# A change to a kernel

A Trainium2 kernel in raw Bass. Each change is traced through the code before it is run; then its result is given, and at the end why.

## The inputs

From the reference program:

~~~python
kernel_name = 'mk_lm_tower_d1_tok_ids512_r4_940e83'
~~~

The reference program's inputs, by name, type and shape:

~~~text
x: int32 [2, 2048]
L0_tok_embed_table: float32 [8000, 128]
L0_tok_conv_w: float32 [128, 3]
L0_tok_gamma: float32 [128]
L0_tok_beta: float32 [128]
L0_attn_ln1_w: float32 [128]
L0_attn_ln1_b: float32 [128]
L0_attn_in_proj_w: float32 [4, 512, 128]
L0_attn_conv_w: float32 [4, 256, 4]
L0_attn_conv_b: float32 [4, 256]
L0_attn_x_proj_w: float32 [4, 40, 256]
L0_attn_dt_proj_w: float32 [4, 256, 8]
L0_attn_dt_proj_b: float32 [4, 256]
L0_attn_A_log: float32 [4, 256, 16]
L0_attn_D_param: float32 [4, 256]
L0_attn_out_proj_w: float32 [4, 128, 256]
L0_attn_block_norm_w: float32 [4, 128]
L0_attn_norm_f_w: float32 [128]
L0_attn_ln2_w: float32 [128]
L0_attn_ln2_b: float32 [128]
L0_attn_fc1_w: float32 [512, 128]
L0_attn_fc1_b: float32 [512]
L0_attn_fc2_w: float32 [128, 512]
L0_attn_fc2_b: float32 [128]
L0_ffn_Wr: float32 [128, 8]
L0_ffn_br: float32 [8]
L0_ffn_W1: float32 [8, 128, 512]
L0_ffn_b1: float32 [8, 512]
L0_ffn_W2: float32 [8, 512, 128]
L0_ffn_b2: float32 [8, 128]
~~~

## The kernel

This version passes the check below. Parts that the changes do not touch are left out, as marked.

~~~python
from contextlib import ExitStack
import concourse.bass as bass
import numpy as np
from concourse import mybir
F32 = mybir.dt.float32
BF16 = mybir.dt.bfloat16
U32 = mybir.dt.uint32
ALU = mybir.AluOpType
ACT = mybir.ActivationFunctionType
AX = mybir.AxisListType.X
ds = bass.ds
P = 128
TC = 512
BATCH = 2
TOK = 4096
NCH = TOK // TC
CPB = NCH // BATCH
TT = TC // P
NL = 4
HV = 2
NS = 16
KC = 4
KT = 3
R = 8
DI = HV * P
UN = HV * NS
ITEMS = NL * NCH
E = 8
# ... lines 29 to 31 left out
SQRT_HALF = 0.5 ** 0.5
LOG_EXP = "natural_log_exp_and_others"
VEC = {}
_at = 0
for _name, _n in (("tok_w", KT), ("tok_gamma", 1), ("tok_beta", 1), ("ln1_w", 1), ("ln1_b", 1), ("norm_f", 1),
                  ("ln2_w", 1), ("ln2_b", 1), ("fc2_b", 1), ("block_norm", NL), ("fc1_b", HB),
                  ("conv_b", NL * HV), ("dt_b", NL * HV), ("D", NL * HV), ("b1", E * HB),
                  ("A", NL * HV * NS)):
    VEC[_name] = _at
    _at += _n
NVEC = _at
CON = {}
_at = 0
for _name, _n in (("ident", P), ("mean", P), ("center", P), ("pick", 2 * NS), ("keep", ITEMS), ("eps", 1), ("one", 1),
                  ("rank", E)):
    CON[_name] = _at
    _at += _n
# ... lines 49 to 59 stand in the diff
        one_round(k)
def later(k):
    return not isinstance(k, int) or k > 0
def lm_tower(nc, tok, embed, vec, con, win_x, win_z, conv_w, xproj, dtw, outw, fc1, fc2, wr, br, w1, w2, b2, out):
    ctx = ExitStack()
    with ctx:
        def sb(name, shape, dt=F32):
            return ctx.enter_context(nc.sbuf_tensor(name, shape, dt))
        def sem(name):
            return ctx.enter_context(nc.semaphore(name))
        psum = ctx.enter_context(nc.psum_tensor("banks", [P, 8, TC], F32))
        def bank(b):
            return psum[:, b, :]
        h0_d = nc.dram_tensor("h0_scratch", [NCH, P, TC], F32, kind="Internal").ap()
        s_d = nc.dram_tensor("s_scratch", [NCH, P, TC], F32, kind="Internal").ap()
        w_d = nc.dram_tensor("front_scratch", [NL, P, NW], F32, kind="Internal").ap()
        V = sb("V", [P, NVEC])
        Cn = sb("Cn", [P, NCON])
        r = sb("r", [P, NCH, TC])
        ident = Cn[:, CON["ident"]:CON["ident"] + P]
        meanw = Cn[:, CON["mean"]:CON["mean"] + P]
        center = Cn[:, CON["center"]:CON["center"] + P]
        eps = Cn[:, CON["eps"]:CON["eps"] + 1]
        one = Cn[:, CON["one"]:CON["one"] + 1]
        def v(name, k=0):
# ... lines 85 to 92 stand in the diff
        zs = sb("zs", [P, 2, HV, TC])
        stack = sb("stack", [96, 2, TC], BF16)
        pick = sb("pick", [96, 2 * NS, P], BF16)
        wf = sb("wf", [P, NW])
        wo = sb("wo", [P, HV, P])
        hn = sb("hn", [P, KC - 1 + TC])
        h_init = sb("h_init", [P, HV, NS])
        sq = sb("sq", [P, TC])
        lnv = sb("lnv", [P, TC])
        rstd = sb("rstd", [P, TC])
        xd = sb("xd", [P, TC])
        rest = sb("rest", [96, TC])
        mid = sb("mid", [96, TC], BF16)
        ea = sb("ea", [P, HV, TC])
        pos = sb("pos", [P, HV, TC])
        w1p = sb("w1p", [P, HV, TC])
        lg = sb("lg", [P, HV, TC])
        small = sb("small", [P, HV, TC])
        small_pos = sb("small_pos", [P, HV, TC])
        yt = sb("yt", [P, TC])
        yz = sb("yz", [P, HV, TC])
# ... lines 114 to 125 left out
        g_tok = h_ring[:, 0:4, :].rearrange("p (s t) c -> p s (t c)", s=2)[:, :, 0:TT * P]
        idx = sb("idx", [P, TOK // P], U32)
        emb = [h_ring[:, 4 + 2 * s:6 + 2 * s, :].rearrange("p a b -> p (a b)")[:, 0:KT - 1 + TC] for s in range(2)]
        ta = [h_ring[:, 8 + s, :] for s in range(2)]
        tb = [h_ring[:, 10 + s, :] for s in range(2)]
        s_sq = [h_ring[:, 12 + s, :] for s in range(2)]
        s_rs = [h_ring[:, 14 + s, :] for s in range(2)]
        s_ln = [decay[:, s, :] for s in range(2)]
        s_y = [decay[:, 2 + s, :] for s in range(2)]
        s_h0 = [prod[:, s, :] for s in range(2)]
        s_s = [prod[:, 2 + s, :] for s in range(2)]
        wx_all = c_all[:, :, :].rearrange("p a b -> p (a b)")[:, 0:NL * DI].rearrange("p (l d) -> p l d", l=NL)
        cw_all = c_all[:, :, :].rearrange("p a b -> p (a b)")[:, NL * DI:NL * DI * (1 + KC)]
        cw_all = cw_all.rearrange("p (l k d) -> p l k d", l=NL, k=KC)
        with nc.Block() as block:
            @block.sync
            def _(sp):
# ... lines 143 to 147 left out
                for l in range(NL):
                    sp.wait_ge(w_zero, l + 1)
                    sp.dma_start(wf[:, W_Z:W_Z + DI], win_z[:, l, :]).then_inc(w_out, 16)
                    for h in range(HV):
                        for rep in range(3):
                            sp.dma_start(wf[:, W_X + h * P + 32 * rep:W_X + h * P + 32 * rep + 32],
                                         xproj[l, :, h, R:R + 2 * NS]).then_inc(w_out, 16)
                        sp.dma_start(wf[:, W_X + h * P + 96:W_X + h * P + 96 + R], xproj[l, :, h, 0:R]).then_inc(w_out, 16)
                    sp.dma_start(wf[96:96 + R, W_DT:W_DT + DI], dtw[l, :, :]).then_inc(w_out, 16)
                    sp.wait_ge(w_out, (11 * l + 10) * 16)
                    sp.wait_ge(picked, l + 2)
                    sp.dma_start(w_d[l, :, :], wf[:, :]).then_inc(w_out, 16)
# ... lines 160 to 174 left out
            def _(pool):
                pool.memset(hn[:, :], 0.0)
# ... lines 177 to 189 left out
            def _(pe):
                pe.wait_ge(loaded, 32)
                def one_round(k):
                    for s in range(2):
                        pe.wait_ge(gathered[s], (k + 1) * 16 * TT)
                        for t in range(TT):
                            last = pe.transpose(bank(4 * s)[:, t * P:(t + 1) * P], g_tok[:, s, t * P:(t + 1) * P], ident)
                        last.then_inc(q0["turned"][s], 1)
                    for m, (src, ready, count) in enumerate(((ta, "tap2", k + 1), (s_h0, "h0_made", k + 1),
# ... lines 199 to 209 left out
            def _(act):
                act.preload_act_table_set(LOG_EXP)
                act.wait_ge(loaded, 32)
                a_all = V[:, VEC["A"]:VEC["A"] + NL * HV * NS]
                act.activation(a_all, a_all, ACT.Exp).then_inc(picked, 1)
                def one_round(k):
# ... lines 216 to 219 left out
                    for m in (1, 2, 3):
# ... lines 221 to 223 left out
                        for s in range(2):
# ... lines 225 to 227 left out
                            act.activation(s_rs[s], s_ln[s], ACT.Exp, scale=-0.5).then_inc(q0["rst"][s], 1)
# ... lines 229 to 242 left out
            def _(dve):
                dve.wait_ge(loaded, 32)
                pk = Cn[0:96, CON["pick"]:CON["pick"] + 2 * NS]
                dve.tensor_copy(pick[:, :, :], pk.unsqueeze(2).to_broadcast([96, 2 * NS, P]))
                dve.memset(wf[:, W_X:NW], 0.0).then_inc(w_zero, 1)
                dve.wait_ge(picked, 1)
                a_all = V[:, VEC["A"]:VEC["A"] + NL * HV * NS]
                dve.tensor_scalar(a_all, a_all, -1.0, None, ALU.mult)
                dve.wait_ge(folded, 32)
                for l in range(NL):
                    if l:
                        dve.wait_ge(neg_a, l)
                    src = wx_all[:, l, :].unsqueeze(1).to_broadcast([P, KC, DI])
                    dve.tensor_tensor(wf[:, 0:KC * DI].rearrange("p (k d) -> p k d", k=KC), src, cw_all[:, l, :, :],
                                      ALU.mult).then_inc(picked, 1)
# ... lines 258 to 263 left out
                def one_round(k):
# ... lines 265 to 269 left out
                    for s in range(2):
                        dve.wait_ge(q0["emb"][s], k + 1)
                        dve.wait_ge(q0["hist"][s], k + 1)
                        dve.tensor_scalar(ta[s], emb[s][:, 0:TC], v("tok_w", 0), None, ALU.mult)\
                           .then_inc(q0["tap0"][s], 1)
                        dve.wait_ge(q0["tap0"][s], k + 2)
                        dve.scalar_tensor_tensor(tb[s], emb[s][:, 1:1 + TC], v("tok_w", 1), ta[s], ALU.mult, ALU.add)\
                           .then_inc(q0["tap1"][s], 1)
                        dve.wait_ge(q0["tap1"][s], k + 1)
                        dve.scalar_tensor_tensor(ta[s], emb[s][:, 2:2 + TC], v("tok_w", 2), tb[s], ALU.mult, ALU.add)\
                           .then_inc(q0["tap2"][s], 1)
                    for m in (1, 2, 3):
                        for s in range(2):
# ... lines 283 to 286 left out
                            dve.tensor_tensor(s_s[s] if m == 2 else s_y[s], bank(4 * s + 1), s_rs[s], ALU.mult)\
# ... lines 288 to 297 left out
        xs_in = sem("xs_in")
# ... lines 299 to 312 left out
        bank_full = sem("bank_full")
        bank_free = sem("bank_free")
        b_full = sem("b_full")
        decay_in = sem("decay_in")
        c_in = sem("c_in")
        drive_in = sem("drive_in")
        scanned = sem("scanned")
        kept = sem("kept")
        prod_in = sem("prod_in")
        prod_used = sem("prod_used")
        yt_in = sem("yt_in")
        yz_in = sem("yz_in")
        o_full = sem("o_full")
        def col(t, k):
            return t[:, ds(k, 1)] if not isinstance(k, int) else t[:, k:k + 1]
        def par(t, i, h):
            return t[:, i % 2, h, :]
        def par2(t, i):
# ... lines 331 to 341 stand in the diff
                def load(j):
                    l = j // NCH
                    if not isinstance(j, int) or j > 0:
                        sp.wait_ge(bank_full, fill(j - 2, ("dt", 1)) + 1)
                    src = w_d[l, :, :]
                    sp.dma_start(wf[:, :], src).then_inc(front_in, 16)
                def load_out(j):
                    l = j // NCH
                    if not isinstance(j, int) or j > 0:
                        sp.wait_ge(o_full, j)
                    src = outw[l, :, :]
# ... lines 353 to 361 stand in the diff
                    f = fill(i, use)
                    if not isinstance(f, int) or f >= 2:
                        pe.wait_ge(bank_free, f - 1)
                def bring(i, u):
                    g = UN * i + u
                    h, n = (u % UN) // NS, u % NS
# ... lines 368 to 376 stand in the diff
                    take(i, use)
                    if n == 0:
                        pe.wait_ge(stack_in, j + 1)
                    pe.matmul(shared(i, use), pick[:, NS + n, :], par_s(j), start=True, stop=True)\
                      .then_inc(bank_full, 1)
                def add_up(i, u):
                    g, h, n = UN * i + u, u // NS, u % NS
                    if n == 0 and h == 0 and (not isinstance(i, int) or i > 0):
                        pe.wait_ge(yt_in, 2 * i - 1)
# ... lines 386 to 392 stand in the diff
                    for h in range(HV):
                        mm = pe.matmul(bank(Y[1]), wo[:, h, :], yz[:, h, :], start=(h == 0), stop=(h == HV - 1))
# ... lines 395 to 465 stand in the diff
            def _(act):
                def decays(i, u):
                    g, h, n = UN * i + u, (u % UN) // NS, u % NS
# ... lines 469 to 477 stand in the diff
                    if not isinstance(j, int) or j > 0:
                        act.wait_ge(prod_in, UN * (j - 1) + NS + n + 1)
                    act.activation(c_all[:, n, :], shared(i, use), ACT.Copy).then_inc(c_in, 1)
                    act.wait_ge(c_in, NS * j + n + 1)
                    act.sem_inc(bank_free, 1)
                def front(i, step):
                    j = i + 1
                    l = j // NCH
                    if step == "square":
                        act.wait_ge(r_ready, j + 1)
                        act.activation(sq[:, :], chunk(j), ACT.Square).then_inc(squared, 1)
                    elif step == "rstd":
                        act.wait_ge(bank_full, fill(i, ("stat", 0)) + 1)
                        act.activation(lnv[:, :], shared(i, ("stat", 0)), ACT.Ln, bias=eps).then_inc(bank_free, 1)
                        act.wait_ge(bank_free, fill(i, ("stat", 0)) + 1)
                        act.activation(rstd[:, :], lnv[:, :], ACT.Exp, scale=-0.5).then_inc(rstd_in, 1)
                    elif step in ("z0", "z1"):
                        h = int(step[1])
                        act.wait_ge(bank_full, fill(i, ("z", h)) + 1)
                        act.activation(ea[:, h, :], shared(i, ("z", h)), ACT.Copy).then_inc(bank_free, 1)
                    elif step == "silu":
                        if not isinstance(j, int) or j > 1:
                            act.wait_ge(yz_in, 2 * j - 2)
                        for h in range(HV):
                            act.wait_ge(bank_full, fill(i, ("x", h)) + 1)
                            act.activation(par(xs, j, h), shared(i, ("x", h)), ACT.Silu,
                                           bias=col(V, VEC["conv_b"] + l * HV + h)).then_inc(xs_in, 1)
                            act.wait_ge(xs_in, 2 * j + h + 1)
# ... lines 506 to 508 left out
                    elif step == "xd":
                        act.wait_ge(bank_full, fill(i, ("xd", 0)) + 1)
                        act.activation(xd[:, :], shared(i, ("xd", 0)), ACT.Copy).then_inc(xd_in, 1)
                        act.wait_ge(xd_in, j + 1)
                        act.sem_inc(bank_free, 1)
                    elif step in ("dt0", "dt1"):
                        h = int(step[2])
                        act.wait_ge(bank_full, fill(i, ("dt", h)) + 1)
                        if h == 0:
                            act.wait_ge(z_raw, j + 1)
                        dtb = col(V, VEC["dt_b"] + l * HV + h)
                        act.activation(ea[:, h, :], shared(i, ("dt", h)), ACT.Abs, bias=dtb).then_inc(abs_in, 1)
                        act.activation(pos[:, h, :], shared(i, ("dt", h)), ACT.Relu, bias=dtb).then_inc(bank_free, 1)
                    elif step == "exp":
                        act.wait_ge(abs_in, 2 * j + 2)
                        act.activation(ea[:, :, :], ea[:, :, :], ACT.Exp, scale=-1.0).then_inc(exp_in, 1)
                        act.wait_ge(exp_in, j + 1)
                        if not isinstance(j, int) or j > 0:
                            act.wait_ge(delta_in, j)
                        act.activation(small[:, :, :], ea[:, :, :], ACT.Square, scale=SQRT_HALF).then_inc(half_sq, 1)
# ... lines 529 to 555 stand in the diff
                body(ITEMS - 1, False, True)
            @block.vector
            def _(dve):
                def drive(i, u):
                    g, h = UN * i + u, (u % UN) // NS
# ... lines 561 to 570 stand in the diff
                    dve.wait_ge(drive_in, g + 1)
                    if not isinstance(g, int) or g >= NS:
# ... lines 573 to 579 stand in the diff
                    dve.wait_ge(scanned, UN * i + NS * (h + 1))
                    dve.tensor_scalar(h_init[:, h, :], h_ring[:, :, TC - 1:TC].rearrange("p n a -> p (n a)"),
                                      col(Cn, CON["keep"] + j), None, ALU.mult).then_inc(kept, 1)
                def gate(i, h):
                    dve.wait_ge(prod_used, UN * i + NS * (h + 1))
                    dve.scalar_tensor_tensor(yt[:, :], par(xs, i, h), col(V, VEC["D"] + (i // NCH) * HV + h),
                                             bank(Y[h]), ALU.mult, ALU.add).then_inc(yt_in, 1)
                    dve.wait_ge(yt_in, 2 * i + h + 1)
                    if h == 0 and (not isinstance(i, int) or i > 0):
                        dve.wait_ge(o_full, i)
                    dve.tensor_tensor(yz[:, h, :], yt[:, :], par(zs, i, h), ALU.mult).then_inc(yz_in, 1)
                def residual(i):
                    dve.wait_ge(o_full, i + 1)
                    dve.tensor_tensor(chunk(i), chunk(i), bank(Y[1]), ALU.add).then_inc(r_ready, 1)
                def front(i, step):
                    j = i + 1
                    l = j // NCH
                    if step == "hn":
                        if not isinstance(j, int) or j > 0:
                            dve.wait_ge(bank_full, fill(i - 1, ("x", 1)) + 1)
                        dve.tensor_scalar(hn[:, 0:KC - 1], hn[:, TC:TC + KC - 1], col(Cn, CON["keep"] + j), None,
                                          ALU.mult).then_inc(hist_in, 1)
                        dve.wait_ge(hist_in, j + 1)
                        dve.wait_ge(rstd_in, j + 1)
                        dve.scalar_tensor_tensor(hn[:, KC - 1:KC - 1 + TC], chunk(j), col(V, VEC["block_norm"] + l),
                                                 rstd[:, :], ALU.mult, ALU.mult).then_inc(hn_in, 1)
                    elif step == "hi":
                        dve.wait_ge(xd_in, j + 1)
                        dve.tensor_copy(par_s(j, 0, 96), xd[0:96, :]).then_inc(part_in, 1)
                    elif step == "rest":
                        dve.wait_ge(part_in, 3 * j + 1)
                        dve.tensor_tensor(rest[:, :], xd[0:96, :], par_s(j, 0, 96), ALU.subtract).then_inc(part_in, 1)
                    elif step == "mid":
                        dve.wait_ge(part_in, 3 * j + 2)
                        dve.tensor_copy(mid[:, :], rest[:, :]).then_inc(part_in, 1)
                    elif step == "lo":
                        dve.wait_ge(part_in, 3 * j + 3)
                        dve.tensor_copy(par_s(j, 32, 64), mid[32:64, :])
                        dve.tensor_tensor(par_s(j, 64, 96), rest[64:96, :], mid[64:96, :], ALU.subtract)\
                           .then_inc(stack_in, 1)
                    elif step == "plus":
                        dve.wait_ge(exp_in, j + 1)
                        dve.tensor_scalar(w1p[:, :, :], ea[:, :, :], 1.0, None, ALU.add).then_inc(plus_in, 1)
                    elif step == "err":
                        dve.wait_ge(ln_in, j + 1)
                        dve.scalar_tensor_tensor(w1p[:, :, :], w1p[:, :, :], -1.0, ea[:, :, :], ALU.add, ALU.subtract)\
                           .then_inc(err_in, 1)
                    elif step == "diff":
                        dve.wait_ge(base_in, j + 1)
                        dve.tensor_tensor(lg[:, :, :], lg[:, :, :], w1p[:, :, :], ALU.subtract).then_inc(soft, 1)
                    elif step == "choose":
                        dve.wait_ge(soft, 2 * j + 1)
                        dve.scalar_tensor_tensor(lg[:, :, :], ea[:, :, :], SMALL, lg[:, :, :], ALU.is_ge, ALU.mult)\
                           .then_inc(soft, 1)
                    elif step == "delta":
                        dve.wait_ge(soft, 2 * j + 2)
                        dve.tensor_tensor(par2(delta, j), lg[:, :, :], small_pos[:, :, :], ALU.add).then_inc(delta_in, 1)
                    elif step == "du":
                        dve.wait_ge(delta_in, j + 1)
# ... lines 639 to 646 stand in the diff
                            drive(i, u + 1)
                        if u == 0 and not first:
                            keep(i - 1, 1)
                        if u == NS and not last:
                            keep(i, 0)
                        scan(i, u, not last)
                        if u == 5 and not first:
# ... lines 654 to 660 stand in the diff
                                front(i, step)
                for slot in sorted(FRONT):
                    for step in FRONT[slot]:
                        front(-1, step)
                drive(0, 0)
                body(0, True, False)
                with dve.Fori(1, ITEMS - 1) as i:
                    body(i, False, False)
                body(ITEMS - 1, False, True)
                gate(ITEMS - 1, 1)
                residual(ITEMS - 1)
            @block.gpsimd
            def _(pool):
                def weigh(i, u):
                    g, h, n = UN * i + u, u // NS, u % NS
# ... lines 676 to 684 stand in the diff
                        pool.wait_ge(half_sq, j + 1)
                        pool.tensor_tensor(small[:, :, :], ea[:, :, :], small[:, :, :], ALU.subtract)\
                            .then_inc(small_in, 1)
                    elif step == "small_pos":
                        pool.wait_ge(small_in, j + 1)
                        pool.tensor_tensor(small_pos[:, :, :], small[:, :, :], pos[:, :, :], ALU.add)
# ... lines 691 to 697 stand in the diff
                        if not last:
                            for step in FRONT.get(u, []):
                                front(i, step)
                for slot in sorted(FRONT):
                    for step in FRONT[slot]:
                        front(-1, step)
                body(0, False)
                with pool.Fori(1, ITEMS - 1) as i:
                    body(i, False)
                body(ITEMS - 1, True)
        tail(nc, ctx, sem, bank, v, V, Cn, r, ident, meanw, center, eps, h0_d, s_d, fc1, fc2, wr, br, w1, w2, b2, out,
             h_ring, c_all, decay, prod, delta, du, xs, zs, sb)
def tail(nc, ctx, sem, bank, v, V, Cn, r, ident, meanw, center, eps, h0_d, s_d, fc1, fc2, wr, br, w1, w2, b2, out,
         h_ring, c_all, decay, prod, delta, du, xs, zs, sb):
    names = ["s_in", "h0_in", "sqd", "var", "rst", "logd", "cen", "scl", "hid", "hsum", "mlp1", "g_in", "mlp2", "a1", "h1",
             "xn", "out_kept", "rt", "lgt", "mx", "eq", "rk", "rm", "oh", "oht", "ohs", "b2f", "acc0", "th1",
# ... lines 714 to 716 left out
    flat = c_all[:, :, :].rearrange("p a b -> p (a b)")
    w1_s = flat[:, 0:E * HB * P].rearrange("p (e n) -> p e n", e=E)
    w2_s = flat[:, E * HB * P:2 * E * HB * P].rearrange("p (e k o) -> p e k o", e=E, k=HB)
    fc1_s = decay[:, 0, :]
    fc2_s = decay[:, 1, :].rearrange("p (k o) -> p k o", k=HB)
    wr_s = decay[:, 2, 0:E]
    br_s = decay[:, 2, E:2 * E]
    b2_s = decay[0:E, 3, 0:P]
    D = [delta[:, s, :, :] for s in range(2)]
    s_in = [D[s][:, 0, :] for s in range(2)]
    h0_in = [D[s][:, 1, :] for s in range(2)]
    sqb = [du[:, s, 0, :] for s in range(2)]
    lnb = [du[:, s, 1, :] for s in range(2)]
    rsb = [xs[:, s, 0, :] for s in range(2)]
    tmp = [xs[:, s, 1, :] for s in range(2)]
    hsum = [zs[:, s, 0, :] for s in range(2)]
    xn = [zs[:, s, 1, :] for s in range(2)]
    gel = [h_ring[:, 4 * s:4 * s + 4, :] for s in range(2)]
    hid = [h_ring[:, 8 + 4 * s:12 + 4 * s, :] for s in range(2)]
    h1 = [prod[:, s, :] for s in range(2)]
    acc = [prod[:, 2 + s, :] for s in range(2)]
    route = sb("route", [P, 2, 6, TT, E])
    top = sb("top", [P, 2, 2, TT])
    oht = sb("oht", [E, 2, TC])
# ... lines 741 to 749 left out
    with nc.Block() as block:
# ... lines 751 to 775 left out
        def _(pe):
            pe.wait_ge(w_loaded, 7 * 16)
            def one_round(k):
# ... lines 779 to 795 left out
                for s in range(2):
                    for b in range(HB):
                        pe.wait_ge(q["g_in"][s], HB * k + b + 1)
                        mm = pe.matmul(bank(4 * s + 2), fc2_s[:, b, :], gel[s][:, b, :], start=(b == 0),
                                       stop=(b == HB - 1))
                    mm.then_inc(q["mlp2"][s], 1)
# ... lines 802 to 805 left out
                for s in range(2):
                    pe.wait_ge(q["scl"][s], 2 * k + 2)
                    for t in range(TT):
                        mm = pe.matmul(bank(4 * s)[:, t * E:(t + 1) * E], xn[s][:, t * P:(t + 1) * P], wr_s,
                                       start=True, stop=True)
                    mm.then_inc(q["rt"][s], 1)
                for s in range(2):
                    pe.wait_ge(q["oh"][s], k + 1)
                    for t in range(TT):
                        mm = pe.transpose(bank(4 * s + 1)[0:E, t * P:(t + 1) * P], oh[s][:, t, :], ident)
                    mm.then_inc(q["oht"][s], 1)
                for s in range(2):
                    pe.wait_ge(q["ohs"][s], k + 1)
                    for t in range(TT):
                        mm = pe.matmul(bank(4 * s + 2)[:, t * P:(t + 1) * P], oht[:, s, t * P:(t + 1) * P], b2_s,
                                       start=True, stop=True)
                    mm.then_inc(q["b2f"][s], 1)
                for s in range(2):
                    pe.wait_ge(q["ohs"][s], k + 1)
                    for t in range(TT):
                        mm = pe.transpose(bank(4 * s + 1)[:, t * P:(t + 1) * P], h1[s][:, t * P:(t + 1) * P], ident)
                    mm.then_inc(q["th1"][s], 1)
# ... lines 828 to 833 left out
                def down(s, e):
# ... lines 835 to 839 left out
                    for t in range(TT):
                        for b in range(HB):
                            mm = pe.matmul(bank(4 * s + 2)[:, t * P:(t + 1) * P], hid[s][:, b, t * P:(t + 1) * P],
                                           w2_s[:, e, b, :], start=(b == 0), stop=(b == HB - 1))
                    mm.then_inc(q["dn"][s], 1)
# ... lines 845 to 856 left out
        def _(act):
            def one_round(k):
                act.preload_act_table_set(LOG_EXP)
                def rs(m, s):
# ... lines 861 to 863 left out
                    act.activation(rsb[s], lnb[s], ACT.Exp, scale=-0.5).then_inc(q["rst"][s], 1)
                def square(m, s):
# ... lines 866 to 873 left out
                for s in range(2):
                    square(1, s)
# ... lines 876 to 887 left out
                for s in range(2):
                    square(2, s)
# ... lines 890 to 905 left out
        def _(dve):
            dve.wait_ge(w_loaded, 7 * 16)
            def one_round(k):
# ... lines 909 to 911 left out
                def hidden(s):
                    dve.wait_ge(q["rst"][s], 3 * k + 1)
                    dve.scalar_tensor_tensor(tmp[s], chunk(k, s), v("norm_f"), rsb[s], ALU.mult, ALU.mult)\
# ... lines 915 to 919 left out
                def scaled(m, dst):
                    def f(s):
                        dve.wait_ge(q["rst"][s], 3 * k + m + 1)
                        dve.tensor_tensor(dst[s], bank(4 * s + 1), rsb[s], ALU.mult).then_inc(q["scl"][s], 1)
# ... lines 924 to 938 left out
                for s in range(2):
# ... lines 940 to 948 left out
                    dve.tensor_tensor(rk[s], eq[s], rank, ALU.mult).then_inc(q["rk"][s], 1)
# ... lines 950 to 959 left out
                for e in range(E):
                    for s in range(2):
                        dve.wait_ge(q["dn"][s], E * k + e + 1)
                        dve.tensor_tensor(tmp[s].rearrange("p (t c) -> p t c", t=TT),
                                          bank(4 * s + 2).rearrange("p (t c) -> p t c", t=TT),
                                          oh[s][:, :, e:e + 1].to_broadcast([P, TT, P]), ALU.mult)\
# ... lines 966 to 973 left out
def kernel(**inputs):
# ... lines 975 to 980 left out
    vec = np.concatenate([
# ... lines 982 to 985 left out
        a[pre + "A_log"].reshape(NL, HV, P, NS).transpose(2, 0, 1, 3).reshape(P, NL * HV * NS)], axis=1)
    con = np.zeros((P, NCON), np.float32)
    con[:, CON["ident"]:CON["ident"] + P] = np.eye(P)
    con[:, CON["mean"]:CON["mean"] + P] = 1.0 / P
    con[:, CON["center"]:CON["center"] + P] = np.eye(P) - 1.0 / P
    con[:, CON["pick"]:CON["pick"] + 2 * NS] = np.arange(P)[:, None] % (2 * NS) == np.arange(2 * NS)[None, :]
    con[:, CON["keep"]:CON["keep"] + ITEMS] = np.arange(ITEMS)[None, :] % CPB != 0
# ... lines 993 to 996 left out
    arrays = {
# ... lines 998 to 1001 left out
        "win_x": win[:, :, 0:DI],
        "win_z": win[:, :, DI:2 * DI],
        "conv_w": a[pre + "conv_w"].transpose(0, 2, 1),
        "xproj": a[pre + "x_proj_w"].reshape(NL, R + 2 * NS, HV, P).transpose(0, 3, 2, 1),
        "dtw": a[pre + "dt_proj_w"].transpose(0, 2, 1),
        "outw": a[pre + "out_proj_w"].reshape(NL, P, HV, P).transpose(0, 3, 2, 1).reshape(NL, P, HV * P),
# ... lines 1008 to 1022 left out
~~~

## The check

Each version is built for the chip and then run in the instruction-level simulator with its race detector on. The run must end, and the outputs must be finite and agree with the reference within bounds. A version can fail by a data race, a semaphore race, a deadlock, NaN or inf, wrong values, a read of memory that it has not written, or a refusal by the build. The simulator fills memory that was never written with NaN and refuses most reads of bytes that still belong to an earlier tile. The race detector takes semaphore waits and drains, with what follows from them, as order. Queue order serves between TensorE's matmuls and transposes, except in the row-tile case below; on another engine it does not order a compute instruction's write after an earlier compute instruction's read, whatever the distance. It also counts as data races, when nothing orders them, two engines on one PSUM bank and 32-partition quadrant, reads included; two matmuls from different row tiles of one tiling mode into one bank and quadrant; and two Pool instructions in which different Q7 cores both read or both write the same 16 partitions, the cores being counted from each operand's start partition. A wait on an engine's compute instruction covers its earlier compute instructions. Most reads of SBUF or PSUM bytes last written under another tensor's name are refused, padding included.

## Change 1, to the kernel above

~~~diff
--- before.py
+++ after.py
@@ -49,11 +49,19 @@
 NCON = _at
 W_TAP, W_Z, W_X, W_DT = 0, KC * DI, KC * DI + DI, KC * DI + 2 * DI
 NW = W_DT + DI
-BANK_USES = ([("C", n) for n in range(12, NS)]
-             + [("stat", 0), ("z", 0), ("z", 1), ("x", 0), ("x", 1), ("xd", 0), ("dt", 0), ("dt", 1)]
-             + [("C", n) for n in range(12)])
+ND, NP = 4, 8
+NB = 4
+LEAD_B, LEAD_A, LAG = 3, 3, 4
+FILLS = {0: [("C", 8)], 1: [("C", 9), ("stat", 0)], 2: [("C", 10)], 3: [("C", 11)], 4: [("C", 12), ("C", 13)],
+         5: [("C", 14), ("z", 0)], 6: [("C", 15), ("z", 1)], 10: [("x", 0)], 14: [("x", 1)], 17: [("xd", 0)],
+         19: [("dt", 0)], 20: [("dt", 1)]}
+FILLS.update({24 + n: [("C", n)] for n in range(8)})
+BANK_USES = [use for slot in sorted(FILLS) for use in FILLS[slot]]
 BANK_AT = {use: k for k, use in enumerate(BANK_USES)}
 NBU = len(BANK_USES)
+FIRST_USES = [use for use in BANK_USES if use[0] != "C" or use[1] < 8]
+FIRST_AT = {use: k for k, use in enumerate(FIRST_USES)}
+LAST_AT = {use: k for k, use in enumerate([use for use in BANK_USES if use[0] == "C" and use[1] >= 8])}
 def rounds(eng, one_round):
     one_round(0)
     with eng.Fori(1, CPB) as k:
@@ -85,8 +93,8 @@
             return V[:, VEC[name] + k:VEC[name] + k + 1]
         h_ring = sb("h_ring", [P, NS, TC])
         c_all = sb("c_all", [P, NS, TC])
-        decay = sb("decay", [P, 4, TC])
-        prod = sb("prod", [P, 4, TC])
+        decay = sb("decay", [P, ND, TC])
+        prod = sb("prod", [P, NP, TC])
         delta = sb("delta", [P, 2, HV, TC])
         du = sb("du", [P, 2, HV, TC])
         xs = sb("xs", [P, 2, HV, TC])
@@ -331,11 +339,17 @@
             return t[:, i % 2, :, :]
         def chunk(i):
             return r[:, i % NCH, :]
+        def place(i, use):
+            if isinstance(i, int) and i in (-1, ITEMS - 1):
+                return (FIRST_AT if i < 0 else LAST_AT)[use]
+            return BANK_AT[use]
         def fill(i, use):
-            return NBU * i + (NBU - 4) + BANK_AT[use]
+            if isinstance(i, int) and i < 0:
+                return place(i, use)
+            return NBU * i + len(FIRST_USES) + place(i, use)
         def shared(i, use):
-            return bank(6 + BANK_AT[use] % 2)
-        Y, BB, DR = (0, 1), (2, 3), (4, 5)
+            return bank(6 + place(i, use) % 2)
+        Y, BB = (0, 1), (2, 3, 4, 5)
         with nc.Block() as block:
             @block.sync
             def _(sp):
@@ -353,9 +367,11 @@
                     sp.dma_start(wo[:, :, :].rearrange("p h n -> p (h n)"), src).then_inc(out_in, 16)
                 load(0)
                 load_out(0)
-                with sp.Fori(1, ITEMS) as j:
-                    load(j)
+                load(1)
+                with sp.Fori(1, ITEMS - 1) as j:
+                    load(j + 1)
                     load_out(j)
+                load_out(ITEMS - 1)
             @block.tensor
             def _(pe):
                 def take(i, use):
@@ -368,9 +384,9 @@
                     ii = i + u // UN
                     if u % UN == 0:
                         pe.wait_ge(stack_in, ii + 1)
-                    if not isinstance(g, int) or g >= 2:
-                        pe.wait_ge(drive_in, g - 1)
-                    pe.matmul(bank(BB[u % 2]), pick[:, n, :], par_s(ii), start=True, stop=True).then_inc(b_full, 1)
+                    if not isinstance(g, int) or g >= NB:
+                        pe.wait_ge(scanned, g - NB + 1)
+                    pe.matmul(bank(BB[u % NB]), pick[:, n, :], par_s(ii), start=True, stop=True).then_inc(b_full, 1)
                 def par_s(i):
                     return stack[:, i % 2, :]
                 def bring_c(i, j, n, use):
@@ -386,7 +402,7 @@
                     if n == 0 and h == 1 and (not isinstance(i, int) or i > 0):
                         pe.wait_ge(r_ready, NCH + i)
                     pe.wait_ge(prod_in, g + 1)
-                    pe.matmul(bank(Y[h]), ident, prod[:, u % 4, :], start=(n == 0), stop=(n == NS - 1)).then_inc(prod_used, 1)
+                    pe.matmul(bank(Y[h]), ident, prod[:, u % NP, :], start=(n == 0), stop=(n == NS - 1)).then_inc(prod_used, 1)
                 def project(i):
                     pe.wait_ge(yz_in, 2 * i + 2)
                     pe.wait_ge(out_in, 16 * (i + 1))
@@ -395,71 +411,73 @@
                     mm.then_inc(o_full, 1)
                 def front(i, step):
                     j = i + 1
-                    if step == "stat":
+                    what, h = step[0], step[1]
+                    if what == "stat":
                         take(i, ("stat", 0))
                         pe.wait_ge(squared, j + 1)
                         pe.matmul(shared(i, ("stat", 0)), meanw, sq[:, :], start=True, stop=True).then_inc(bank_full, 1)
-                    elif step[0] == "z":
-                        h = int(step[1])
+                    elif what == "z":
                         take(i, ("z", h))
                         if h == 0:
                             pe.wait_ge(hn_in, j + 1)
                             pe.wait_ge(front_in, 16 * (j + 1))
                         pe.matmul(shared(i, ("z", h)), wf[:, W_Z + h * P:W_Z + h * P + P], hn[:, KC - 1:KC - 1 + TC],
                                   start=True, stop=True).then_inc(bank_full, 1)
-                    elif step in ("x0", "x1"):
-                        h = int(step[1])
-                        take(i, ("x", h))
-                        for k in range(KC):
-                            o = W_TAP + k * DI + h * P
-                            mm = pe.matmul(shared(i, ("x", h)), wf[:, o:o + P], hn[:, k:k + TC],
-                                           start=(k == 0), stop=(k == KC - 1))
-                        mm.then_inc(bank_full, 1)
-                    elif step == "xd":
-                        take(i, ("xd", 0))
-                        pe.wait_ge(xs_in, 2 * j + 2)
-                        for h in range(HV):
-                            mm = pe.matmul(shared(i, ("xd", 0)), wf[:, W_X + h * P:W_X + h * P + P], par(xs, j, h),
-                                           start=(h == 0), stop=(h == HV - 1))
-                        mm.then_inc(bank_full, 1)
-                    elif step in ("dt0", "dt1"):
-                        h = int(step[2])
+                    elif what == "x":
+                        k = step[2]
+                        if k == 0:
+                            take(i, ("x", h))
+                        o = W_TAP + k * DI + h * P
+                        mm = pe.matmul(shared(i, ("x", h)), wf[:, o:o + P], hn[:, k:k + TC],
+                                       start=(k == 0), stop=(k == KC - 1))
+                        if k == KC - 1:
+                            mm.then_inc(bank_full, 1)
+                    elif what == "xd":
+                        if h == 0:
+                            take(i, ("xd", 0))
+                            pe.wait_ge(xs_in, 2 * j + 2)
+                        mm = pe.matmul(shared(i, ("xd", 0)), wf[:, W_X + h * P:W_X + h * P + P], par(xs, j, h),
+                                       start=(h == 0), stop=(h == HV - 1))
+                        if h == HV - 1:
+                            mm.then_inc(bank_full, 1)
+                    elif what == "dt":
                         take(i, ("dt", h))
                         if h == 0:
                             pe.wait_ge(xd_in, j + 1)
                         pe.matmul(shared(i, ("dt", h)), wf[:, W_DT + h * P:W_DT + h * P + P], xd[:, :],
                                   start=True, stop=True).then_inc(bank_full, 1)
-                FRONT = {4: ["stat"], 7: ["z0"], 8: ["z1"], 9: ["x0"], 11: ["x1"], 14: ["xd"], 16: ["dt0"], 17: ["dt1"]}
+                FRONT = {1: [("stat", 0)], 5: [("z", 0)], 6: [("z", 1)], 16: [("xd", 0)], 17: [("xd", 1)],
+                         19: [("dt", 0)], 20: [("dt", 1)]}
+                FRONT.update({7 + 4 * h + k: [("x", h, k)] for h in range(HV) for k in range(KC)})
                 def body(i, first, last):
                     for u in range(UN):
-                        w = u - 3
+                        w = u - LAG
                         if w >= 0:
                             add_up(i, w)
                         elif not first:
                             add_up(i - 1, w + UN)
-                        if u + 2 < UN or not last:
-                            bring(i, u + 2)
-                        if u < 4:
-                            bring_c(i, i, 12 + u, ("C", 12 + u))
+                        if u + LEAD_B < UN or not last:
+                            bring(i, u + LEAD_B)
+                        for use in FILLS.get(u, []):
+                            if use[0] == "C" and (use[1] >= 8 or not last):
+                                bring_c(i, i if use[1] >= 8 else i + 1, use[1], use)
                         if u == 7 and not first:
                             project(i - 1)
                         if not last:
                             for step in FRONT.get(u, []):
                                 front(i, step)
-                            if 20 <= u:
-                                bring_c(i, i + 1, u - 20, ("C", u - 20))
                 for slot in sorted(FRONT):
                     for step in FRONT[slot]:
                         front(-1, step)
-                for n in range(12):
+                for n in range(8):
                     bring_c(-1, 0, n, ("C", n))
-                bring(0, 0)
-                bring(0, 1)
+                for u in range(LEAD_B):
+                    bring(0, u)
                 body(0, True, False)
                 with pe.Fori(1, ITEMS - 1) as i:
                     body(i, False, False)
                 body(ITEMS - 1, False, True)
-                for u in range(UN - 3, UN):
+                for u in range(UN - LAG, UN):
                     add_up(ITEMS - 1, u)
                 project(ITEMS - 1)
             @block.scalar
@@ -469,9 +487,9 @@
                     ii = i + u // UN
                     if u % UN == 0:
                         act.wait_ge(delta_in, ii + 1)
-                    if not isinstance(g, int) or g >= 4:
-                        act.wait_ge(scanned, g - 3)
-                    act.activation(decay[:, u % 4, :], par(delta, ii, h), ACT.Exp,
+                    if not isinstance(g, int) or g >= ND:
+                        act.wait_ge(scanned, g - ND + 1)
+                    act.activation(decay[:, u % ND, :], par(delta, ii, h), ACT.Exp,
                                    scale=col(V, VEC["A"] + (ii // NCH) * UN + h * NS + n)).then_inc(decay_in, 1)
                 def copy_c(i, j, n, use):
                     act.wait_ge(bank_full, fill(i, use) + 1)
@@ -529,27 +547,33 @@
                     elif step == "ln":
                         act.wait_ge(plus_in, j + 1)
                         act.activation(lg[:, :, :], w1p[:, :, :], ACT.Ln).then_inc(ln_in, 1)
-                FRONT = {2: ["square"], 5: ["rstd"], 8: ["z0"], 9: ["z1"], 12: ["silu"], 15: ["xd"], 17: ["dt0"],
-                         18: ["dt1"], 19: ["exp"], 21: ["ln"]}
+                FRONT = {0: ["square"], 2: ["rstd"], 6: ["z0"], 7: ["z1"], 15: ["silu"], 18: ["xd"], 20: ["dt0"],
+                         21: ["dt1"], 22: ["exp"], 24: ["ln"]}
                 def body(i, first, last):
                     for u in range(UN):
-                        if u + 2 < UN or not last:
-                            decays(i, u + 2)
-                        if u < 4:
-                            copy_c(i, i, 12 + u, ("C", 12 + u))
+                        if u + LEAD_A < UN or not last:
+                            decays(i, u + LEAD_A)
+                        if u == 0 and not first:
+                            copy_c(i - 1, i, 7, ("C", 7))
+                        for use in FILLS.get(u - 1, []):
+                            if use[0] == "C" and (use[1] >= 8 or not last):
+                                copy_c(i, i if use[1] >= 8 else i + 1, use[1], use)
+                            elif use == ("stat", 0) and not last:
+                                front(i, "rstd")
+                            elif use[0] == "z" and not last:
+                                front(i, "z%d" % use[1])
                         if not last:
                             for step in FRONT.get(u, []):
-                                front(i, step)
-                            if 20 <= u:
-                                copy_c(i, i + 1, u - 20, ("C", u - 20))
+                                if step not in ("rstd", "z0", "z1"):
+                                    front(i, step)
                 act.preload_act_table_set(LOG_EXP)
                 for slot in sorted(FRONT):
                     for step in FRONT[slot]:
                         front(-1, step)
-                for n in range(12):
+                for n in range(8):
                     copy_c(-1, 0, n, ("C", n))
-                decays(0, 0)
-                decays(0, 1)
+                for u in range(LEAD_A):
+                    decays(0, u)
                 body(0, True, False)
                 with act.Fori(1, ITEMS - 1) as i:
                     body(i, False, False)
@@ -561,10 +585,8 @@
                     ii = i + u // UN
                     if u % UN == 0:
                         dve.wait_ge(du_in, ii + 1)
-                    if not isinstance(g, int) or g >= 2:
-                        dve.wait_ge(scanned, g - 1)
                     dve.wait_ge(b_full, g + 1)
-                    dve.tensor_tensor(bank(DR[u % 2]), par(du, ii, h), bank(BB[u % 2]), ALU.mult).then_inc(drive_in, 1)
+                    dve.tensor_tensor(bank(BB[u % NB]), par(du, ii, h), bank(BB[u % NB]), ALU.mult).then_inc(drive_in, 1)
                 def scan(i, u, keeps):
                     g, h, n = UN * i + u, u // NS, u % NS
                     dve.wait_ge(decay_in, g + 1)
@@ -573,7 +595,7 @@
                         dve.wait_ge(prod_in, g - NS + 1)
                     if n == 0 and (not isinstance(g, int) or g > 0):
                         dve.wait_ge(kept, 2 * i + h if h == 0 or keeps else 2 * i)
-                    dve.tensor_tensor_scan(h_ring[:, n, :], decay[:, u % 4, :], bank(DR[u % 2]),
+                    dve.tensor_tensor_scan(h_ring[:, n, :], decay[:, u % ND, :], bank(BB[u % NB]),
                                            h_init[:, h, n:n + 1], ALU.mult, ALU.add).then_inc(scanned, 1)
                 def keep(i, h):
                     j = i + 1
@@ -639,8 +661,8 @@
                         dve.tensor_tensor(par2(du, j), par2(delta, j), par2(xs, j), ALU.mult).then_inc(du_in, 1)
                 def par_s(i, a, b):
                     return stack[a:b, i % 2, :]
-                FRONT = {6: ["hn"], 15: ["hi"], 16: ["rest"], 17: ["mid"], 18: ["lo"], 20: ["plus"], 22: ["err"],
-                         24: ["diff"], 25: ["choose"], 26: ["delta"], 27: ["du"]}
+                FRONT = {4: ["hn"], 18: ["hi"], 19: ["rest"], 20: ["mid"], 21: ["lo"], 23: ["plus"], 24: ["err"],
+                         26: ["diff"], 27: ["choose"], 28: ["delta"], 29: ["du"]}
                 def body(i, first, last):
                     for u in range(UN):
                         if u + 1 < UN or not last:
@@ -654,7 +676,7 @@
                             gate(i - 1, 1)
                         if u == 9 and not first:
                             residual(i - 1)
-                        if u == 20:
+                        if u == 22:
                             gate(i, 0)
                         if not last:
                             for step in FRONT.get(u, []):
@@ -676,9 +698,9 @@
                     if h == 0:
                         pool.wait_ge(c_in, NS * i + n + 1)
                     pool.wait_ge(scanned, g + 1)
-                    if not isinstance(g, int) or g >= 4:
-                        pool.wait_ge(prod_used, g - 3)
-                    pool.tensor_tensor(prod[:, u % 4, :], h_ring[:, n, :], c_all[:, n, :], ALU.mult).then_inc(prod_in, 1)
+                    if not isinstance(g, int) or g >= NP:
+                        pool.wait_ge(prod_used, g - NP + 1)
+                    pool.tensor_tensor(prod[:, u % NP, :], h_ring[:, n, :], c_all[:, n, :], ALU.mult).then_inc(prod_in, 1)
                 def front(i, step):
                     j = i + 1
                     if step == "small":
@@ -691,7 +713,7 @@
                     elif step == "base":
                         pool.wait_ge(err_in, j + 1)
                         pool.tensor_tensor(w1p[:, :, :], w1p[:, :, :], small[:, :, :], ALU.add).then_inc(base_in, 1)
-                FRONT = {19: ["small"], 20: ["small_pos"], 22: ["base"]}
+                FRONT = {22: ["small"], 23: ["small_pos"], 24: ["base"]}
                 def body(i, last):
                     for u in range(UN):
                         weigh(i, u)
~~~

### Trace

1. The hunks, in order.
 - Constants: ND, NP = 4, 8, NB = 4, LEAD_B, LEAD_A, LAG = 3, 3, 4, a FILLS table from which BANK_USES is derived, and FIRST_AT and LAST_AT.
 - `prod` grows from 4 to 8 slots.
 - `place`, `fill` and `shared` are renumbered. DR is dropped and BB becomes banks 2 to 5.
 - SP: load runs one item ahead of load_out.
 - PE: `bring` waits on `scanned`; `add_up` uses `prod[u % NP]`; the front is split by tap; slots move.
 - ACT: decays lead by 3; C copies and stat/z follow FILLS one slot late.
 - DVE: drive works in place in BB and loses a `scanned` wait; scan reads BB; front and gate slots move.
 - Pool: the `prod` wait and index change; front slots move.

2. Does the numbering agree with issue order? BANK_USES is C8, C9, stat, C10, C11, C12, C13, C14, z0, C15, z1, x0, x1, xd, dt0, dt1, C0..C7, so NBU = 24. FIRST_USES has 16 entries and LAST has 8. The prologue fills are 0..15. Item 0 starts at 24*0+16 = 16, item 1 at 40, and body 31 at 24*31+16 = 760, one past body 30's C7 (720+16+23 = 759). All bases are even, so bank 6 + place%2 matches fill parity. Place -1 and ITEMS-1 (31) appear only as Python ints.

3. Does ACT free banks in that order? Slot 1 copies C8, slot 2 C9 and rstd, 3 C10, 4 C11, 5 C12 and C13, 6 C14 and z0, 7 C15 and z1, 15 silu (x0, x1), 18 xd, 20 and 21 dt, 25..31 C0..C6. Slot 0 of the next body copies `copy_c(i - 1, i, 7, ("C", 7))`. For i = 31, i-1 = 30 uses BANK_AT, as PE did; body 0 skips it because the prologue copied C7. Orders match. For z0's `then_inc(bank_free)` followed by C15's `sem_inc`, the c_in wait covers the earlier z0 instruction, so the increments are ordered.

4. Can splitting x and xd disturb a shared bank? x0 takes at k == 0 in slot 7 and increments in slot 10; x1 runs in slots 11..14, xd in 16 and 17. No other shared fill is issued in slots 7..17. x0 has place 11, bank 7, and needs C15 (place 9) freed: `take` waits for f-1. x1 waits for z1. Matmuls into Y and BB between taps touch other banks, and `start` clears only its own bank, as the Trainium skill's PSUM page says. The accumulation stays intact.

5. In-place drive. `tensor_tensor(bank(BB[u % NB]), du, bank(BB[u % NB]))` has one PSUM input, fp32 output and equal patterns, so the VectorE rule of one PSUM tensor input holds. The removed `scanned` wait guarded DR. Now drive 4 writes bank 2, last read by scan 0; `bring` for g = 4 waits scanned >= 1, then increments b_full to 5, for which drive waits. At g = 36 the wait is 33, which is scan 32. PE and DVE are therefore ordered on each of banks 2..5. Scan still waits drive_in g+1.

6. Did that removed wait cover yt or h_init? `yt` is rewritten by a later gate; scans between the gates wait on newer drive_in values, covering the earlier read. `keep` waits on `scanned` itself, and scan at n == 0 waits on `kept`. Nothing is opened.

7. Rings. decays(u+3) at slot u waits scanned >= g-3, so slot 3 (g = 6) waits for scan 2, freeing decay[2]. Pool g = 8 waits prod_used >= 1, freeing prod[0]; PE reads prod[u % 8], and 32 is a multiple of 8, so tail units 28..31 use slots 4..7. The PE epilogue adds 28..31. h_ring is still guarded by prod_in g-15. c_all[n] is rewritten after prod_in UN*(j-1)+NS+n+1: C7 for item 1 needs product 23 of item 0, which is ready.

8. Is there a cycle around slots 1..7? PE slot 1 needs C7 freed (ACT 0), C8 freed (ACT 1) and squared (ACT 0). ACT 2 rstd leads to DVE 4 hn, then PE 5 z0. PE 5 C14 needs C12 freed at ACT 5, which waits for scan 4; scan 4 needs BB fill 4 (PE 1) and decay 4 (ACT 1). PE 6 C15 needs ACT 6, which waits for scan 5. DVE 5 gate(i-1,1) needs add 31, at PE 3. PE 7 project needs that gate. Every edge points to an earlier point.

9. Late slots: ACT 15 silu, PE 16/17 xd, ACT 18, PE 19/20 dt, ACT 20/21, ACT 22 exp, DVE 23 plus, ACT 24 ln, DVE 24 err, Pool 24 base, DVE 26 diff, 28 delta, 29 du. ACT 29 needs delta for the next item, while DVE 28 needs only decay 28, from ACT 25. DVE 22 gate(i,0) needs add 15, at PE 19. DVE 31 drive(32) needs PE 29's bring and du at 29. PE 29's bring waits stack_in from DVE 21. No cycle appears.

10. SP. load(1) waits fill(-1, dt1)+1 = 8, the eighth prologue fill. In the loop, load(j+1) waits fill(j-1, dt1)+1; j = 1 gives 16+15+1 = 32. z0 now precedes project on PE: could SP hold back wf? load(j) precedes load_out(j-1), whose o_full comes from slot 7, so slot 5 finds wf. Loads reach item 31, and load_out(31) closes the list. hn's `fill(i - 1, ("x", 1))` at i = 0 gives 4+1 = 5, correct for the prologue.

11. Write-after-read across items: z0 rewrites `ea` at slot 6, after ACT waited delta_in for the item whose `ea` it overwrites, which follows Pool base and DVE choose. `pos`, `small` and `lg` are later still. `rstd` is rewritten after ACT had waited a z fill that followed hn. xs and zs of item i+1 wait yz_in 2i. These close.

12. Space. With HB = 4, suggested by the tail's 4-slot views, the bytes are: V and Cn 2644, r 16384, h_ring and c_all 65536, decay 8192, prod 16384, delta/du/xs/zs 32768, stack 2048, pick 8192, wf 7168, wo 1024, hn 2060, h_init 128, sq/lnv/rstd/xd 8192, rest 2048, mid 1024, six fp32 pairs 24576, yt and yz 6144, idx 128, route/top/oht 5696. The total is 210336 against about 212,800, leaving about 2,400. Lines 114 to 125 and 741 to 749 are left out; any tensor there would have to fit in that.

13. Weighing: no race, cycle or misnumbering was found. The riskiest new access is the in-place drive in BB, closed by `pe.wait_ge(scanned, g - NB + 1)` together with b_full. The remaining doubt is the narrow space margin. The forecast is a pass.

Verdict before the run: it passes the check (chance of passing: 86 in 100).

### Result

The version passed the check.

## Why change 1 passed

A near version deadlocked:

~~~text
DeadlockException: Deadlock detected!
simulate(): machine quiescent with 15 timeline(s) still parked — deadlock:
  Core 0: SP waits for PE, PE waits for SP.
  The program has branches, so an instruction said to be still to come may never run.
  Core 0: SP is stuck at I-5916 (FusedRegOps, just before kernel.py:363): o_full (Sem175) is 0 and must be >= 1. PE I-1027 (Matmult, kernel.py:404) would add 1, but comes 14 instructions after I-997, where PE is stuck; 2 more instructions would add to it.
[cut]
~~~

From that version to this one:

~~~diff
--- before.py
+++ after.py
@@ -62,4 +62,5 @@
 FIRST_USES = [use for use in BANK_USES if use[0] != "C" or use[1] < 8]
 FIRST_AT = {use: k for k, use in enumerate(FIRST_USES)}
+LAST_AT = {use: k for k, use in enumerate([use for use in BANK_USES if use[0] == "C" and use[1] >= 8])}
 def rounds(eng, one_round):
     one_round(0)
@@ -339,11 +340,14 @@
         def chunk(i):
             return r[:, i % NCH, :]
+        def place(i, use):
+            if isinstance(i, int) and i in (-1, ITEMS - 1):
+                return (FIRST_AT if i < 0 else LAST_AT)[use]
+            return BANK_AT[use]
         def fill(i, use):
             if isinstance(i, int) and i < 0:
-                return FIRST_AT[use]
-            return NBU * i + len(FIRST_USES) + BANK_AT[use]
+                return place(i, use)
+            return NBU * i + len(FIRST_USES) + place(i, use)
         def shared(i, use):
-            first = isinstance(i, int) and i < 0
-            return bank(6 + (FIRST_AT[use] if first else BANK_AT[use]) % 2)
+            return bank(6 + place(i, use) % 2)
         Y, BB = (0, 1), (2, 3, 4, 5)
         with nc.Block() as block:
@@ -364,7 +368,9 @@
                 load(0)
                 load_out(0)
-                with sp.Fori(1, ITEMS) as j:
-                    load(j)
+                load(1)
+                with sp.Fori(1, ITEMS - 1) as j:
+                    load(j + 1)
                     load_out(j)
+                load_out(ITEMS - 1)
             @block.tensor
             def _(pe):
~~~

The easiest place to break is the order on the SP queue. PE body i issues z0 of item i+1 in slot 5, behind `pe.wait_ge(front_in, 16 * (j + 1))`. `project(i - 1)`, which raises o_full, comes only in slot 7. `load_out(i)` waits `o_full` >= i, so `load(i + 1)` must stand ahead of it on SP. The lines `load(1)`, then `load(j + 1)` before `load_out(j)`, give that order.

The near version issued `load(j)`, then `load_out(j)`. At j = 1 SP waits o_full >= 1 with load(2) behind it. PE in body 1 needs front_in 48 for z0 and so never reaches project(0). The message shows SP at o_full 0, needing 1, and the matmul that would add it 14 instructions after PE's stop at I-997. That I-997 is the z0 wait is likely; the message does not name its semaphore. The rule comes from the code: one queue, waits in order.

The kernel before the change had z0 in slot 7 after project, so its SP order was safe.

LAST_AT removes another gap. With BANK_AT in the last body, C10 would have place 3 and wait for bank_full 764, though only C8 and C9 precede it, so the count would be 763. Not run: the near version stopped earlier.

The in-place drive is ordered by the `scanned` wait in `bring`, then by `b_full`.

On a chip. No chip run of this version is shown, and a pass in the simulator leaves that open.

The trace in hindsight. The forecast was right. Step 10 decided it: "load(j) precedes load_out(j-1), whose o_full comes from slot 7, so slot 5 finds wf" is the order that the near version lacked. Step 2 gave the numbering of the last item, 760 following 759.

Recounted: prologue wait 8, loop wait 32 at j = 1, hn wait 5, scan wait 33 at g = 36, and 210336 bytes with about 2,400 left.

Step 12 rested on HB = 4, inferred from the tail's views, and on left-out lines 114 to 125 and 741 to 749. The pass settles that open doubt: the build found room.

To carry over. When a consumer's wait moves ahead of the instruction that releases another load on the same issuing queue, check that the consumer's load is issued before the queue's wait for that release. When the last item skips some uses of a counted ring, recount its places.
